# A change to a kernel

A Trainium2 kernel in raw Bass. Each change is traced through the code before it is run; then its result is given, and at the end why.

## The inputs

From the reference program:

~~~python
kernel_name = 'mk_adj_resnorm_d2_adj_r2_546a28'
_drawn_inputs = setup_inputs
def setup_inputs(seed: int=0):
    np.random.seed(seed)
    _w = jnp.asarray
    def _rec_inputs():
        import jax
        import jax.numpy as jnp
        _gk = jax.random.key(seed)
        x = -0.0004776 + 1.001 * jax.random.normal(jax.random.fold_in(_gk, 1), (1354, 512), jnp.float32)
        _a = jax.random.bernoulli(jax.random.fold_in(_gk, 2), 0.00295421, (1354, 1354))
        _a = jnp.logical_or(_a, jnp.eye(1354, dtype=bool))
        _af = _a.astype(jnp.float32)
        adj = _af
        return (x, adj)
    x, adj = _rec_inputs()
    def _L0_gnn_setup():
        import jax, jax.numpy as jnp
        import numpy as np
        N, H, E, HEADS = (1500, 512, 10000, 8)
        DK = H // HEADS
        key = jax.random.key(seed)
        k1, k2, k3, k4 = jax.random.split(key, 4)
        inst_feature = jax.random.normal(k1, (N, H), dtype=jnp.float32)
        rel_pair_index = jax.random.randint(k2, (E, 2), 0, N, dtype=jnp.int64)
        agg = jnp.zeros((N, N), dtype=jnp.float32)
        agg = agg.at[rel_pair_index[:, 0], rel_pair_index[:, 1]].set(1.0)
        agg = agg.at[jnp.arange(N), jnp.arange(N)].set(1.0)
        std = float(np.sqrt(2.0 / (H + DK)))
        Wq = jax.random.normal(k3, (H, H), dtype=jnp.float32) * std
        Wk = jax.random.normal(k4, (H, H), dtype=jnp.float32) * std
        bq = jnp.zeros((H,), dtype=jnp.float32)
        bk = jnp.zeros((H,), dtype=jnp.float32)
        return {'inst_feature': inst_feature, 'aggregator_matrix': agg, 'rel_pair_index': rel_pair_index, 'Wq': Wq, 'bq': bq, 'Wk': Wk, 'bk': bk}
    _L0_gnn_all = _L0_gnn_setup()
    _L0_gnn_in = {k: v for k, v in _L0_gnn_all.items() if k in ('rel_pair_index', 'Wq', 'bq', 'Wk', 'bk')}
    del _L0_gnn_all
    def _L1_gnn_setup():
        import jax, jax.numpy as jnp
        import numpy as np
        N = 4096
        IN_FEATURES = 512
        OUT_FEATURES = 512
        key = jax.random.key(seed)
        k_x, k_adj, k_w, k_b = jax.random.split(key, 4)
        x = jax.random.normal(k_x, (N, IN_FEATURES), dtype=jnp.float32)
        adj = jax.random.uniform(k_adj, (N, N), dtype=jnp.float32)
        stdv = 1.0 / np.sqrt(OUT_FEATURES)
        weight = jax.random.uniform(k_w, (IN_FEATURES, OUT_FEATURES), dtype=jnp.float32, minval=-stdv, maxval=stdv)
        bias = jax.random.uniform(k_b, (OUT_FEATURES,), dtype=jnp.float32, minval=-stdv, maxval=stdv)
        return {'x': x, 'adj': adj, 'weight': weight, 'bias': bias}
    _L1_gnn_all = _L1_gnn_setup()
    _L1_gnn_in = {k: v for k, v in _L1_gnn_all.items() if k in ('weight', 'bias')}
    del _L1_gnn_all
    return {'x': x, 'adj': adj, 'L0_gnn_rel_pair_index': _L0_gnn_in['rel_pair_index'], 'L0_gnn_Wq': _L0_gnn_in['Wq'], 'L0_gnn_bq': _L0_gnn_in['bq'], 'L0_gnn_Wk': _L0_gnn_in['Wk'], 'L0_gnn_bk': _L0_gnn_in['bk'], 'L1_gnn_weight': _L1_gnn_in['weight'], 'L1_gnn_bias': _L1_gnn_in['bias']}
def setup_inputs(seed=0):
    import zlib
    import numpy as np
    out = dict(_drawn_inputs(seed))
    spreads = {'L0_gnn_bq': (0.0, 2.0), 'L0_gnn_bk': (0.0, 2.0)}
    factors = {'L0_gnn_Wq': 40.394, 'L0_gnn_Wk': 46.139, 'L1_gnn_bias': 3.95}
    for name, (base, spread) in spreads.items():
        noise = np.random.default_rng([zlib.crc32(name.encode()), seed]).standard_normal(out[name].shape)
        drawn = base * np.exp(spread * noise) if base else spread * noise
        out[name] = jnp.asarray(drawn.astype(out[name].dtype))
    for name, factor in factors.items():
        out[name] = (out[name] * factor).astype(out[name].dtype)
    return out
~~~

## The kernel

This version passes the check below. Parts that the changes do not touch are left out, as marked.

~~~python
import numpy as np
import concourse.bass as bass
from concourse import mybir
from contextlib import ExitStack
N = 1354
H = 512
E = 10000
HEADS = 8
DK = H // HEADS
P = 128
T = (N + P - 1) // P
LAST = N - (T - 1) * P
EVEN = LAST // 16 * 16
FIRST_BLOCKS = 5
NP = T * P
KF = H // P
EP = 125
EC = E // EP
SLOTS = 64
TOP = 8
LOOKED = 44
LEFT = EC - LOOKED
EB = 4
LOOKS = (LEFT + EB - 1) // EB
HOT_PARTS = 3
WORDS_BEFORE = {2: (2,), 3: (3, 4), 4: (5, 6), 5: (7, 8), 6: (9, 10)}
FOLDS_AFTER = {0: (2,), 2: (3, 4), 3: (5, 6), 4: (7, 8), 5: (9, 10)}
COEFS_AFTER = {1: (2, 3), 2: (3, 5), 3: (5, 7), 4: (7, 9), 5: (9, 11)}
MIDDLE = 6
LOOKS_WITHIN = {T - 4: (0, 1), T - 3: (2, 3), T - 2: (4, 5), T - 1: (6, 7)}
LOOKS_IN_MIX = {2: 8}
SELECTS_IN_SUMS = 6
SELECTS_IN_MIX = {5: (6, 7)}
LOOKED_FIRST = LOOKED - 4
BIAS_ROW = SLOTS - 1
EARLY = 3
SPANS = [(0, 512), (512, 1024), (1024, N)]
UNITS = KF * len(SPANS)
HALF = H // 2
BIASES = 2 * KF
OUTS = 6
STAGES = 3
RING = 8
YS = 4
GW = H + 2
XS = 64.0
WS = 256.0
TINY = float(np.float32(1e-7))
A0 = float(np.float32(np.exp(-1e-7)))
EPS = 1e-5
FAR = 4096.0
GONE = -1e30
def resnorm_graph(nc, x, adj, pairs, pairs_left, bq, bk, w1, b1, adj_t, wq_t, wk_t, adj_diag, out):
    f32, f16, i32 = mybir.dt.float32, mybir.dt.float16, mybir.dt.int32
    i16, u8 = mybir.dt.int16, mybir.dt.uint8
    ALU, ACT, AX = mybir.AluOpType, mybir.ActivationFunctionType, mybir.AxisListType
    width = [P] * (T - 1) + [LAST]
    with ExitStack() as ctx:
        def sb(name, shape, dt=f32):
            return ctx.enter_context(nc.sbuf_tensor(name, shape, dt))
        def sem(name):
            return ctx.enter_context(nc.semaphore(name))
        row_dram = nc.dram_tensor("row_dram", [LEFT * EP], f16, kind="Internal").ap()
        col_dram = nc.dram_tensor("col_dram", [LEFT * EP], u8, kind="Internal").ap()
        x1_dram = nc.dram_tensor("x1_dram", [N, H], f32, kind="Internal").ap()
        sums_dram = nc.dram_tensor("sums_dram", [NP, GW], f32, kind="Internal").ap()
        adjT_dram = nc.dram_tensor("adjT_dram", [NP, NP], f16, kind="Internal").ap()
        live_map = nc.dram_tensor("live_map", [N, N], f32, kind="Internal").ap()
        live_flat = live_map.rearrange("i (j o) -> (i j) o", o=1)
        adj_flat = adj.rearrange("i (j o) -> (i j) o", o=1)
# ... lines 71 to 73 left out
        adjT = sb("adjT", [P, T, NP], f16)
        stage = sb("stage", [P, STAGES, NP])
        flat_stage = stage[:, :, :].rearrange("p r n -> p (r n)")
        w1_raw = flat_stage[:, 0:KF * H].rearrange("p (k o) -> p k o", k=KF)
        counts = sb("counts", [P, T, 2])
        wraw = sb("wraw", [P, 3 * KF * H])
        wT = sb("wT", [P, 2, KF, H])
# ... lines 81 to 89 left out
        stackL = sb("stackL", [P, NP], f16)
# ... lines 91 to 102 left out
        earlier = sb("earlier", [P, SLOTS])
# ... lines 104 to 116 left out
        ed_idx = sb("ed_idx", [P, EC], i32)
# ... lines 118 to 136 left out
        seen = sb("seen", [P, TOP])
# ... lines 138 to 140 left out
        pos_all = ed_cand[0:EP]
        slot = sb("slot", [P, 16])
        slot_i = sb("slot_i", [P, 2], i32)
        cols_i = sb("cols_i", [P, 1], i32)
        new_row_i = sb("new_row_i", [P, 1], i32)
        beyond = sb("beyond", [P, 1])
        count_i = sb("count_i", [P, 1], i32)
        raw = wraw[:, :]
        at = 0
        def take(n):
            nonlocal at
            at += n
            return raw[:, at - n:at]
        EXTRA = SLOTS + 3
        xsub, xobj, spread, same, keq, vsame, small = map(take, (H, H, H, P, SLOTS, P, 80))
# ... lines 156 to 176 left out
        tr = [ctx.enter_context(nc.psum_tensor(f"tr{i}", [P, 512], f32)) for i in range(3)]
        tr16 = [b[:, :].bitcast(f16) for b in tr]
        acc = [ctx.enter_context(nc.psum_tensor(f"acc{i}", [P, 512], f32)) for i in range(5)]
        WORD, PRE, TOT, MANY, CMP = 0, EC, EC + TOP, EC + 2 * TOP, EC + 2 * TOP + 4
        edges_loaded, left_loaded, w1_loaded, wq_loaded, wk_loaded, bias_loaded = map(sem, ("edges_loaded", "left_loaded", "w1_loaded", "wq_loaded", "wk_loaded", "bias_loaded"))
        x_loaded = [sem(f"x_loaded{i}") for i in range(T)]
        adj_loaded = [sem(f"adj_loaded{i}") for i in range(RING)]
        diag_loaded, counts_stored, idx_ready, edges_looked_up = map(sem, ("diag_loaded", "counts_stored", "idx_ready", "edges_looked_up"))
        last_looked_up = sem("last_looked_up")
        row_stored, col_stored, row_spread, col_spread = map(sem, ("row_stored", "col_stored", "row_spread", "col_spread"))
        adjT_stored = [sem(f"adjT_stored{i}") for i in range(2)]
        y_stored = [sem(f"y_stored{i}") for i in range(YS)]
        pad_zeroed, consts, slot_consts, late_consts, bit_eye_ready = map(sem, ("pad_zeroed", "consts", "slot_consts", "late_consts", "bit_eye_ready"))
        dve_step, pool_step, edges_split = map(sem, ("dve_step", "pool_step", "edges_split"))
        x_hi, x_lo, w1_hi, w1_lo = map(sem, ("x_hi", "x_lo", "w1_hi", "w1_lo"))
        adj_cast, words_done, words_folded, table_ready = map(sem, ("adj_cast", "words_done", "words_folded", "table_ready"))
# ... lines 193 to 200 left out
        spread_ready, subs_spread, same_ready = map(sem, ("spread_ready", "subs_spread", "same_ready"))
        xsub_T, xobj_T, xsT_ready, xoT_ready, q_done, k_done = map(sem, ("xsub_T", "xobj_T", "xsT_ready", "xoT_ready", "q_done", "k_done"))
        cols_in, scores_ready, scores_spread = map(sem, ("cols_in", "scores_ready", "scores_spread"))
        live_done, exps_in, exps_done, shares_ready, mixed = map(sem, ("live_done", "exps_in", "exps_done", "shares_ready", "mixed"))
        qk_read, change_ready, change_T, dT_hi, dT_lo = map(sem, ("qk_read", "change_ready", "change_T", "dT_hi", "dT_lo"))
        dS_done, right_hi, right_lo = map(sem, ("dS_done", "right_hi", "right_lo"))
        cols_idx_ready, beyond_ready, x1_stored, new_rows_ready, new_rows_in = map(sem, ("cols_idx_ready", "beyond_ready", "x1_stored", "new_rows_ready", "new_rows_in"))
        bias_row_loaded, bias_split, biased, ones_laid, based, out_done, z_ready, z_moments, z_root = map(sem, ("bias_row_loaded", "bias_split", "biased", "ones_laid", "based", "out_done", "z_ready", "z_moments", "z_root"))
        z_stats, z_normed, z_half_normed = map(sem, ("z_stats", "z_normed", "z_half_normed"))
        map_clear, map_idx_ready, map_zeroed, map_marked = map(sem, ("map_clear", "map_idx_ready", "map_zeroed", "map_marked"))
# ... lines 211 to 214 left out
        def adj_room(t):
            n = t % RING
            if n < STAGES:
                return stage[:, n, :]
            if n < 2 * STAGES:
                return wraw[:, (n - STAGES) * NP:(n - STAGES + 1) * NP]
            return wT[:, :, :, :].rearrange("p n k o -> p (n k o)")[:, (n - 2 * STAGES) * NP:(n - 2 * STAGES + 1) * NP]
        def rows(ap2d, t):
            return ap2d[t * P:t * P + width[t], :]
        KEYS = 1
        KEY_TURNS = 5
        ROWS = KEYS + T * KEY_TURNS
        HEAD_TURNS = 4
        TAIL = 5 + HEADS * HEAD_TURNS
        ROW_TURNS = TAIL + 9
        HALVES = ROWS + T * ROW_TURNS
        MIX = HALVES + 1
        MIX_TURNS = 2
        FINISHED = MIX + KF * MIX_TURNS
        ROW_STEPS = 8 + HEADS * 11 + 3 + 3
        def overflow(eng):
            eng.wait_ge(count_ready, 1)
            return eng.If(eng.value_load(count_i[0:1, 0:1], min_val=0, max_val=E) > 1)
# ... lines 238 to 250 left out
        def general_pool(pool):
            pool.wait_ge(map_idx_ready, 1)
            pool.wait_ge(map_zeroed, 16 * T)
            for c in range(EC):
                nc.gpsimd.indirect_dma_start(
                    out=live_flat, out_offset=bass.IndirectOffsetOnAxis(ap=ed_idx[0:EP, c:c + 1], axis=0),
                    in_=ones[0:EP, 0:1], in_offset=None, bounds_check=N * N - 1, oob_is_err=False).then_inc(map_marked, 16)
                pool.wait_ge(map_marked, 16 * (c + 1))
            pool.wait_ge(turn, FINISHED)
# ... lines 260 to 314 left out
        def general_act(act):
            A = nc.scalar
# ... lines 317 to 346 left out
        def general_dve(dve):
            V = nc.vector
# ... lines 349 to 351 left out
            def step(ins):
                nonlocal k
                k += 1
                ins.then_inc(general_step, 1)
                dve.wait_ge(general_step, base + k)
            dve.wait_ge(based, EARLY)
            dve.wait_ge(late_consts, 4)
            for t in range(T):
                dve.wait_ge(x_loaded[t], 32 if t < T - 1 else 64)
            dve.wait_ge(counts_stored, 16)
            for b in range(YS):
                dve.wait_ge(y_stored[b], 16 * len(range(b, T, YS)))
            step(V.tensor_scalar(pos_all, ed_ok[0:EP], -float(N * N), float(N * N), ALU.mult, ALU.add))
            step(V.tensor_tensor(pos_all, pos_all, ed_lin[0:EP], ALU.add))
            V.tensor_copy(ed_idx[0:EP], pos_all).then_inc(map_idx_ready, 1)
            V.memset(d_adj, 0.0).then_inc(map_clear, 1)
            V.memset(d_live, 0.0).then_inc(turn, 1)
# ... lines 369 to 448 left out
        def out_bank(t):
            return (acc[3], tr[1], acc[2], acc[4], acc[0], acc[1])[t % OUTS]
        def last_bank(half):
            return (out_bank(T - 1), tr[0])[half]
        def sum_bank(i):
            return (acc[0], acc[1], tr[2])[i % 3]
        def mix_bank(u):
            return acc[(2, 4, 0, 1)[u % 4]]
        def y4(t):
            return (y if t % 4 < 2 else xd)[:, t % 2, :]
        def edge_slice(n):
            return slice(n * EB * EP, min((n + 1) * EB, LEFT) * EP)
        @block.sync
        def _(sp):
            sp.dma_start(ed_i[0:EP], pairs.rearrange("(p c) two -> p c two", p=EP)).then_inc(edges_loaded, 16)
            def load_adj(t):
                if t >= RING:
                    sp.wait_ge(adj_cast, t - RING + 1)
                if t == 0:
                    sp.dma_start(adj_room(t)[:, 0:FIRST_BLOCKS * P], adj_t[t][:, 0:FIRST_BLOCKS * P]).then_inc(first_loaded, 16)
                    load_x(0)
                    sp.dma_start(adj_room(t)[:, FIRST_BLOCKS * P:NP], adj_t[t][:, FIRST_BLOCKS * P:NP]).then_inc(adj_loaded[t % RING], 16)
                    return
                sp.dma_start(adj_room(t), adj_t[t]).then_inc(adj_loaded[t % RING], 16)
            def load_x(t):
                if t < T - 1:
                    sp.dma_start(x_sb[:, t, :], rows(x, t)).then_inc(x_loaded[t], 16)
                    return
                sp.wait_ge(pad_zeroed, 1)
                for a, b in ((0, EVEN), (EVEN, LAST)):
                    sp.dma_start(x_sb[a:b, t, :], x[t * P + a:t * P + b, :]).then_inc(x_loaded[t], 16)
            load_adj(0)
            for t in range(1, 3):
                load_x(t)
            sp.dma_start(left_i, pairs_left).then_inc(left_loaded, 16)
            load_adj(1)
            for t in range(3, T):
                load_x(t)
            for t in range(2, T):
                load_adj(t)
            sp.dma_start(bias_row[:, :], b1.rearrange("(o h) -> o h", o=1)).then_inc(bias_row_loaded, 16)
            for n, b in enumerate((bq, bk)):
                for k in range(KF):
                    sp.dma_start(bias_col[:, n, k:k + 1], b[k * P:(k + 1) * P].rearrange("(p o) -> p o", o=1)).then_inc(bias_loaded, 16)
            sp.wait_ge(adj_cast, T)
            sp.dma_start(w1_raw, w1.rearrange("(k p) o -> p k o", p=P)).then_inc(w1_loaded, 16)
            sp.wait_ge(edges_looked_up, 16 * LOOKED_FIRST)
            for k in range(T):
                if k >= 2:
                    sp.wait_ge(adjT_stored[k % 2], 16 * (k // 2))
                sp.dma_start(adjT_dram[k * P:(k + 1) * P, :], adjT[:, k, :]).then_inc(adjT_stored[k % 2], 16)
            sp.dma_start(wT[:, 0], wq_t.rearrange("(k p) o -> p k o", p=P)).then_inc(wq_loaded, 16)
            sp.dma_start(wT[:, 1], wk_t.rearrange("(k p) o -> p k o", p=P)).then_inc(wk_loaded, 16)
            sp.wait_ge(bias_split, 2)
            for half in range(2):
                bias_at = 64 * half + BIAS_ROW
                sp.dma_start(stackR[bias_at:bias_at + 1, 1, :], bias_hl[:, half, :]).then_inc(biased, 16)
            sp.wait_ge(x1_lo, T)
            sp.wait_ge(new_rows_in, 16)
            for t in range(T - 1):
                sp.dma_start(x_sb[:, t, :], rows(x1_dram, t)).then_inc(x_loaded[t], 16)
# ... lines 510 to 523 left out
        def _(pool):
# ... lines 525 to 529 left out
            nc.gpsimd.memset(ident[:], 0.0).then_inc(pool_step, 1)
            pool.wait_ge(pool_step, 3)
            nc.gpsimd.affine_select(out=ident16[:], in_=ones16[:], compare_op=ALU.is_equal, fill=0.0,
                                    base=0, pattern=[[-1, P]], channel_multiplier=1).then_inc(consts, 1)
            for k in range(T):
                nc.gpsimd.memset(power[:, k:k + 1], float(2 ** k)).then_inc(consts, 1)
            nc.gpsimd.memset(bit_eye[:, :, P:P + 1], 1.0).then_inc(consts, 1)
            nc.gpsimd.iota(row_no[:], pattern=[[P, T]], base=0, channel_multiplier=1,
                           allow_small_or_imprecise_dtypes=True).then_inc(consts, 1)
            nc.gpsimd.affine_select(out=ident[:], in_=ident[:], compare_op=ALU.not_equal, fill=1.0,
                                    base=0, pattern=[[-1, P]], channel_multiplier=1).then_inc(slot_consts, 1)
            nc.gpsimd.affine_select(out=below16[:], in_=ones16[:], compare_op=ALU.is_gt, fill=0.0,
                                    base=0, pattern=[[1, P]], channel_multiplier=-1).then_inc(slot_consts, 1)
            nc.gpsimd.iota(slot_of[:].rearrange("p (a b) -> p a b", a=2), pattern=[[0, 2], [1, SLOTS]], base=0, channel_multiplier=0,
                           allow_small_or_imprecise_dtypes=True).then_inc(slot_consts, 1)
            nc.gpsimd.memset(beyond[:], 0.0).then_inc(beyond_ready, 1)
            for half in range(2):
                pool.wait_ge(beyond_ready, 1 + half)
                nc.gpsimd.affine_select(out=beyond[:], in_=beyond[:], compare_op=ALU.not_equal, fill=FAR,
                                        base=-(64 * half + BIAS_ROW), pattern=[[0, 1]], channel_multiplier=1).then_inc(beyond_ready, 1)
            pool.wait_ge(idx_ready, 1)
            for c in range(LOOKED):
                nc.gpsimd.indirect_dma_start(
                    out=ed_adj[0:EP, c:c + 1], out_offset=None, in_=adj_flat,
                    in_offset=bass.IndirectOffsetOnAxis(ap=ed_idx[0:EP, c:c + 1], axis=0)).then_inc(edges_looked_up if c < LOOKED_FIRST else last_looked_up, 16)
            nc.gpsimd.memset(earlier[:], 1.0).then_inc(late_consts, 1)
            pool.wait_ge(edges_looked_up, 16 * LOOKED_FIRST)
            pool.wait_ge(last_looked_up, 16 * (LOOKED - LOOKED_FIRST))
            for half in range(2):
                pool.wait_ge(late_consts, 1 + half)
                part = earlier[64 * half:64 * half + 64, :]
                nc.gpsimd.affine_select(out=part, in_=part, compare_op=ALU.is_gt, fill=0.0,
                                        base=0, pattern=[[-1, SLOTS]], channel_multiplier=1).then_inc(late_consts, 1)
            pool.wait_ge(late_consts, 3)
            nc.gpsimd.iota(col_no[:], pattern=[[1, NP]], base=0, channel_multiplier=0,
                           allow_small_or_imprecise_dtypes=True).then_inc(late_consts, 1)
            nc.gpsimd.memset(stackL[:, :], 1.0).then_inc(ones_laid, 1)
            pool.wait_ge(top_ready, 1)
            for c in range(TOP):
                nc.gpsimd.indirect_dma_start(
                    out=found[0:EP, c:c + 1], out_offset=None, in_=adj_flat,
                    in_offset=bass.IndirectOffsetOnAxis(ap=top_i[0:EP, 3, c:c + 1], axis=0)).then_inc(top_found, 16)
            pool.wait_ge(slot_idx_ready, 1)
            nc.gpsimd.indirect_dma_start(
                out=xobj, out_offset=None, in_=x,
                in_offset=bass.IndirectOffsetOnAxis(ap=slot_i[:, 1:2], axis=0)).then_inc(xobj_in, 16)
            nc.gpsimd.indirect_dma_start(
                out=xsub, out_offset=None, in_=x,
                in_offset=bass.IndirectOffsetOnAxis(ap=slot_i[:, 0:1], axis=0)).then_inc(xsub_in, 16)
            pool.wait_ge(counts_stored, 16)
            for b in range(YS):
                pool.wait_ge(y_stored[b], 16 * len(range(b, T, YS)))
            nc.gpsimd.indirect_dma_start(
                out=gsub, out_offset=None, in_=sums_dram,
                in_offset=bass.IndirectOffsetOnAxis(ap=slot_i[:, 0:1], axis=0)).then_inc(gsub_in, 16)
            pool.wait_ge(ones_laid, 1)
            pool.wait_ge(cols_idx_ready, 1)
            for b in range(2):
                pool.wait_ge(adjT_stored[b], 16 * len(range(b, T, 2)))
            nc.gpsimd.indirect_dma_start(
                out=stackL[:, :], out_offset=None, in_=adjT_dram,
                in_offset=bass.IndirectOffsetOnAxis(ap=cols_i[:, 0:1], axis=0), bounds_check=NP - 1, oob_is_err=False).then_inc(cols_in, 16)
            pool.wait_ge(x1_stored, 16 * T)
            pool.wait_ge(new_rows_ready, 2)
            nc.gpsimd.indirect_dma_start(
                out=x1_dram, out_offset=bass.IndirectOffsetOnAxis(ap=new_row_i[0:BIAS_ROW, 0:1], axis=0),
                in_=q[0:BIAS_ROW], in_offset=None, bounds_check=N - 1, oob_is_err=False).then_inc(new_rows_in, 16)
            for rows_in in (xsub_in, xobj_in, cols_in, gsub_in, new_rows_in):
                pool.wait_ge(rows_in, 16)
            with overflow(pool):
                general_pool(pool)
        @block.scalar
        def _(act):
            def cast_adj(t):
                blocks = adj_room(t).rearrange("p (k i) -> p k i", k=T)
                if t == 0:
                    act.wait_ge(first_loaded, 16)
                    nc.scalar.copy(adjT[:, 0:FIRST_BLOCKS, 0:P], blocks[:, 0:FIRST_BLOCKS]).then_inc(first_cast, 1)
                    high_x(0)
                    act.wait_ge(adj_loaded[0], 16)
                    nc.scalar.copy(adjT[:, FIRST_BLOCKS:T, 0:P], blocks[:, FIRST_BLOCKS:T]).then_inc(adj_cast, 1)
                else:
                    act.wait_ge(adj_loaded[t % RING], 16 * (t // RING + 1))
                    nc.scalar.copy(adjT[:, :, t * P:(t + 1) * P], blocks).then_inc(adj_cast, 1)
            def root(s, floor):
                return nc.scalar.activation(s[:, 10:11], s[:, 7:8], ACT.Sqrt, bias=floor)
            def high_x(t):
                act.wait_ge(x_loaded[t], 16 if t < T - 1 else 32)
                nc.scalar.mul(xs[:, 0, t, :], x_sb[:, t, :], XS).then_inc(x_hi, 1)
            act.dma_start(aii_all, adj_diag).then_inc(diag_loaded, 16)
            act.wait_ge(consts, 1)
            nc.scalar.activation(table_loader[:, 0:1], eps[:], ACT.Sqrt)
            act.wait_ge(consts, 2)
            for k in range(T):
                nc.scalar.mul(bit_eye[:, k, 0:P], ident16[:], float(2 ** k)).then_inc(bit_eye_ready, 1)
            cast_adj(0)
            for t in range(1, 3):
                high_x(t)
            cast_adj(1)
            for t in range(3, T):
                high_x(t)
# ... lines 631 to 655 left out
            def mix_high(u):
                i, j = SPANS[u // KF]
                act.wait_ge(mix_done, u + 1)
                nc.scalar.mul(mix[:, 0, u % KF, i:j], mix_bank(u)[:, 0:j - i], 1.0 / XS).then_inc(mix_hi, 1)
# ... lines 660 to 706 left out
        def _(dve):
            steps = 0
            def step(ins):
                nonlocal steps
                steps += 1
                ins.then_inc(dve_step, 1)
                dve.wait_ge(dve_step, steps)
            V = nc.vector
# ... lines 715 to 726 left out
            def edge_keys():
                step(V.tensor_tensor(eok, e[:, :, 0], e[:, :, 1], ALU.not_equal))
                step(V.tensor_tensor(eok, eok, ein, ALU.mult))
                step(V.scalar_tensor_tensor(ed_key[0:EP], e[:, :, 0], 2048.0, e[:, :, 1], ALU.mult, ALU.add))
                step(V.scalar_tensor_tensor(ed_key[0:EP], ed_key[0:EP], 1.0, eok, ALU.add, ALU.mult))
            def split_left():
                dve.wait_ge(left_loaded, 16)
                step(V.tensor_copy(left, left_i))
                step(V.tensor_scalar(left_n.bitcast(f32), left, 0.0, float(N), ALU.is_lt, ALU.mult))
                step(V.tensor_tensor(left, left, left_n.bitcast(f32), ALU.add))
                step(V.tensor_copy(left_n, left))
                step(V.tensor_scalar(left_n, left_n, P - 1, None, ALU.bitwise_and))
                V.tensor_copy(row16[:], left_n[:, :, 0]).then_inc(edges_split, 1)
                V.tensor_copy(col8[:], left_n[:, :, 1]).then_inc(edges_split, 1)
            def edge_bits():
                whole, block_no = ed_n[0:EP, LOOKED:EC], ed_block[0:EP, LOOKED:EC]
                step(V.tensor_copy(whole, e[:, LOOKED:EC, 1]))
                step(V.tensor_scalar(block_no, whole, 7, 15, ALU.logical_shift_right, ALU.bitwise_and))
                step(V.tensor_scalar(block_no, block_no, 127, 1 << 23, ALU.add, ALU.mult))
                step(V.tensor_copy(ed_bit[0:EP, LOOKED:EC], block_no.bitcast(f32)))
            def split_x(t):
                dve.wait_ge(x_hi, t + 1)
                V.scalar_tensor_tensor(xs[:, 1, t, :], x_sb[:, t, :], XS, xs[:, 0, t, :],
                                       ALU.mult, ALU.subtract).then_inc(x_lo, 1)
            def fold(i):
                bank, new = tr[i % 2], fold_in[:, i % 2, :]
                dve.wait_ge(words_done, i + 1)
                V.scalar_tensor_tensor(counts[:, i, 0:1], bank[:, P:P + 1], XS, two_c0[:, i:i + 1], ALU.mult, ALU.add).then_inc(dve_step, 1)
                (V.scalar_tensor_tensor(folded[:] if i == 0 else new, ident16[:], diag_bit[:, i:i + 1], bank[:, 0:P], ALU.mult, ALU.add)
                 ).then_inc(words_folded, 1)
                if i:
                    dve.wait_ge(words_folded, i + 1)
                    V.tensor_tensor(folded[:], folded[:], new, ALU.bitwise_or).then_inc(dve_step, 1)
                nonlocal steps
                steps += 2 if i else 1
            def coefs(first, last):
                dve.wait_ge(dve_step, steps)
                col = slice(first, last)
                step(V.reciprocal(gain[:, col], counts[:, col, 0]))
                step(V.tensor_tensor(inv[:, col], gain[:, col], neg_c0[:, col], ALU.mult))
                step(V.tensor_scalar(inv[:, col], inv[:, col], 1.0, None, ALU.add))
                V.scalar_tensor_tensor(eps_row[:, col], inv[:, col], EPS, inv[:, col], ALU.mult, ALU.mult).then_inc(coefs_ready, last - first)
            def moments(s, v):
                step(V.bn_stats(s[:, 0:6], v))
                return V.bn_aggr(s[:, 6:8], s[:, 0:6])
            def scale_shift(s):
                step(V.reciprocal(s[:, 8:9], s[:, 10:11]))
                return V.tensor_scalar(s[:, 9:10], s[:, 6:7], -1.0, s[:, 8:9], ALU.mult, ALU.mult)
            def hot_part(n):
                a, b = LEFT * EP * n // HOT_PARTS, LEFT * EP * (n + 1) // HOT_PARTS
                dve.wait_ge(row_spread, 16)
                V.tensor_scalar(hot[:, a:b], hot[:, a:b], row_no[:, 0:1], None, ALU.is_equal).then_inc(hot_ready, 1)
            def pick(n):
                dve.wait_ge(looked, n + 1)
                dve.wait_ge(col_spread, 16)
                part, bank = edge_slice(n), tr[n % 2]
                V.scalar_tensor_tensor(hot[:, part], cols[:, part], row_no[:, 0:1], bank[:, 0:part.stop - part.start],
                                       ALU.is_equal, ALU.mult).then_inc(picked, 1)
            def mix_low(u):
                i, j = SPANS[u // KF]
                dve.wait_ge(mix_hi, u + 1)
                V.scalar_tensor_tensor(mix[:, 1, u % KF, i:j], mix_bank(u)[:, 0:j - i], 1.0 / XS, mix[:, 0, u % KF, i:j],
                                       ALU.mult, ALU.subtract).then_inc(mix_lo, 1)
# ... lines 790 to 795 left out
            step(V.tensor_scalar(neg_c0, aii_all, XS, -XS / A0, ALU.mult, ALU.add))
            step(V.tensor_scalar(two_c0, neg_c0, -2.0, None, ALU.mult))
            step(V.scalar_tensor_tensor(diag_bit, aii_all, -1.0, power, ALU.mult, ALU.mult))
            split_left()
            for t in range(3, 9):
                split_x(t)
            fold(0)
            for t in range(9, T):
                split_x(t)
            coefs(0, 1)
            fold(1)
            coefs(1, 2)
            edge_bits()
            edge_keys()
            def add_sums(i):
                dve.wait_ge(sums_done, i + 1)
                dve.wait_ge(coefs_ready, i + 1)
                if i >= YS:
                    dve.wait_ge(x1_ready, i - YS + 1)
                    dve.wait_ge(y_stored[i % YS], 16 * (i // YS))
                V.scalar_tensor_tensor(y4(i), sum_bank(i)[:, :], gain[:, i:i + 1], x_sb[:, i, :],
                                       ALU.mult, ALU.add).then_inc(y_ready, 1)
                dve.wait_ge(y_ready, i + 1)
                if i >= 2:
                    dve.wait_ge(x1_ready, i - 1)
                moments(st[:, i % 2], y4(i)).then_inc(moments_ready, 1)
            def scale_shift_of(i):
                dve.wait_ge(root_ready, i + 1)
                scale_shift(st[:, i % 2]).then_inc(stats_ready, 1)
            def low_x1(i):
                dve.wait_ge(x1_hi, i + 1)
                V.scalar_tensor_tensor(x1s[:, 1, i, :], x_sb[:, i, :], XS, x1s[:, 0, i, :],
                                       ALU.mult, ALU.subtract).then_inc(x1_lo, 1)
# ... lines 829 to 855 left out
            step(V.tensor_copy(word, acc[3][0:EP, WORD:WORD + LEFT]))
            step(V.tensor_tensor(word, word, bit, ALU.bitwise_and))
            step(V.scalar_tensor_tensor(cand[:, LOOKED:EC], word, 0.0, ekey[:, LOOKED:EC], ALU.is_gt, ALU.mult))
            dve.wait_ge(edges_looked_up, 16 * LOOKED_FIRST)
            dve.wait_ge(last_looked_up, 16 * (LOOKED - LOOKED_FIRST))
            step(V.scalar_tensor_tensor(cand[:, 0:LOOKED], ed_adj[0:EP], 1.0, ekey[:, 0:LOOKED], ALU.is_equal, ALU.mult))
            step(V.max(best, cand))
            step(V.tensor_copy(ti[:, 0], best))
# ... lines 864 to 893 left out
            dve.wait_ge(compacted, 1)
            step(V.tensor_copy(slot[:, 0:3], acc[3][:, CMP:CMP + 3]))
            V.tensor_copy(slot_i[:], slot[:, 0:2]).then_inc(slot_idx_ready, 1)
            dve.wait_ge(beyond_ready, 3)
            V.tensor_tensor(cols_i[:], slot[:, 0:1], beyond[:], ALU.add).then_inc(cols_idx_ready, 1)
            step(V.scalar_tensor_tensor(total[:], acc[3][:, MANY:MANY + 1], 2.0 * SLOTS, seen[:, TOP - 1:TOP], ALU.mult, ALU.add))
            V.tensor_scalar(count_i[:], total[:], float(E), None, ALU.min).then_inc(count_ready, 1)
            step(V.tensor_scalar(fits, total[:], 1.0, None, ALU.is_le))
# ... lines 902 to 1026 left out
            def finish_stats(t):
                dve.wait_ge(z_root, t + 1)
                scale_shift(st[:, t % 2]).then_inc(z_stats, 1)
# ... lines 1030 to 1062 left out
        def _(pe):
            mm = nc.tensor.matmul
            def keep_warm(n):
                for _ in range(n):
                    mm(tr[2][:, 0:P], ones16[:], ones16[:], start=True, stop=True)
            def words(t):
                pe.wait_ge(adj_cast, t + 1)
                if t >= 2:
                    pe.wait_ge(words_folded, t - 1)
                for k in range(T):
                    last = mm(tr[t % 2][:, 0:P + 1], adjT[:, k, t * P:(t + 1) * P], bit_eye[:, k, :], start=(k == 0), stop=(k == T - 1))
                last.then_inc(words_done, 1)
            def sum_neighbours(i, ks):
                for k in ks:
                    if i == 0:
                        pe.wait_ge(x_lo, k + 1)
                    for half in range(2):
                        last = mm(sum_bank(i)[:, :], adjT[0:width[k], k, i * P:(i + 1) * P], xs[0:width[k], half, k, :],
                                  start=(k == 0 and half == 0), stop=(k == T - 1 and half == 1))
                    if k == T - 1:
                        last.then_inc(sums_done, 1)
            def look(n):
                part = edge_slice(n)
                if n == 0:
                    pe.wait_ge(words_folded, T)
                    pe.wait_ge(table_ready, 1)
                pe.wait_ge(hot_ready, -(-part.stop * HOT_PARTS // (LEFT * EP)))
                if n >= 2:
                    pe.wait_ge(picked, n - 1)
                mm(tr[n % 2][:, 0:part.stop - part.start], table[:], hot[:, part], start=True, stop=True).then_inc(looked, 1)
            def select(n):
                pe.wait_ge(picked, n + 1)
                for c in range(n * EB, min((n + 1) * EB, LEFT)):
                    last = mm(acc[3][0:EP, WORD + c:WORD + c + 1], hot[:, c * EP:(c + 1) * EP], ones16[:, 0:1], start=True, stop=True)
                if n == LOOKS - 1:
                    last.then_inc(selected, 1)
# ... lines 1099 to 1174 left out
            def project(bank, n, rows_T):
                for o in range(KF):
                    for k in range(KF):
                        last = mm(bank[:, o * SLOTS:(o + 1) * SLOTS], wT[:, n, k, o * P:(o + 1) * P],
                                  rows_T[:, k * SLOTS:(k + 1) * SLOTS], start=(k == 0), stop=(k == KF - 1))
                return last
# ... lines 1181 to 1211 left out
            mix_rows(126, UNITS * T)
            def base(bank, t, columns):
                for k in range(KF):
                    for n, (a, b) in enumerate(((0, 0), (0, 1), (1, 0))):
                        last = mm(bank, mix[:, a, k, t * P:(t + 1) * P], whl[:, b, k, columns], start=(k == 0 and n == 0), stop=False)
                return last
            def correct(bank, t, columns):
                if t == 0:
                    pe.wait_ge(cols_in, 16)
                    pe.wait_ge(right_hi, 2)
                    pe.wait_ge(right_lo, 1)
                    pe.wait_ge(biased, 32)
                mm(bank, stackL[:, t * P:(t + 1) * P], stackR[:, 1, columns], start=False, stop=True).then_inc(out_done, 1)
            everything = slice(0, H)
            for t in range(EARLY):
                pe.wait_ge(mix_lo, (4, 4, 9)[t])
                base(out_bank(t)[:, :], t, everything).then_inc(based, 1)
            with overflow(pe):
                general_pe(pe, base)
# ... lines 1231 to 1240 left out
                columns = slice(half * HALF, (half + 1) * HALF)
                base(last_bank(half)[:, 0:HALF], T - 1, columns)
                correct(last_bank(half)[:, 0:HALF], T - 1, columns)
_INS = ['x', 'adj', 'L0_gnn_rel_pair_index', 'pairs_left', 'L0_gnn_bq', 'L0_gnn_bk', 'L1_gnn_weight', 'L1_gnn_bias', 'adj_T', 'L0_gnn_Wq_T', 'L0_gnn_Wk_T', 'adj_diag']
def lay_out(inputs):
    laid = dict(inputs)
    adj = np.asarray(inputs["adj"])
    padded = np.zeros((NP, NP), adj.dtype)
    padded[:N, :N] = adj
    laid["adj_T"] = padded.reshape(T, P, T, P).transpose(0, 3, 2, 1).reshape(T, P, NP)
    pairs = np.asarray(inputs["L0_gnn_rel_pair_index"])
    laid["pairs_left"] = pairs.reshape(EP, EC, 2)[:, LOOKED:].transpose(1, 0, 2)
    laid["adj_diag"] = np.diagonal(padded).reshape(T, P).T
    for name in ("L0_gnn_Wq", "L0_gnn_Wk"):
        laid[name + "_T"] = np.asarray(inputs[name]).T
    return laid
def kernel(**inputs):
# ... lines 1258 to 1264 left out
    for name in _INS:
        a = _np.ascontiguousarray(inputs[name])
        arrays[f"in_{name}"] = a
        args.append(nc.dram_tensor(f"in_{name}", a.shape, _mybir.dt.from_np(a.dtype), kind="ExternalInput").ap())
    args.append(nc.dram_tensor("out_0", (N, H), _mybir.dt.float32, kind="ExternalOutput").ap())
# ... lines 1270 to 1273 left out
~~~

## The check

Each version is built for the chip and then run in the instruction-level simulator with its race detector on. The run must end, and the outputs must be finite and agree with the reference within bounds. A version can fail by a data race, a semaphore race, a deadlock, NaN or inf, wrong values, a read of memory that it has not written, or a refusal by the build. The simulator fills memory that was never written with NaN and refuses most reads of bytes that still belong to an earlier tile. The race detector takes semaphore waits and drains, with what follows from them, as order. Queue order serves between TensorE's matmuls and transposes, except in the row-tile case below; on another engine it does not order a compute instruction's write after an earlier compute instruction's read, whatever the distance. It also counts as data races, when nothing orders them, two engines on one PSUM bank and 32-partition quadrant, reads included; two matmuls from different row tiles of one tiling mode into one bank and quadrant; and two Pool instructions in which different Q7 cores both read or both write the same 16 partitions, the cores being counted from each operand's start partition. A wait on an engine's compute instruction covers its earlier compute instructions. Most reads of SBUF or PSUM bytes last written under another tensor's name are refused, padding included.

## Change 1, to the kernel above

~~~diff
--- before.py
+++ after.py
@@ -31,7 +31,6 @@
 LOOKS_IN_MIX = {2: 8}
 SELECTS_IN_SUMS = 6
 SELECTS_IN_MIX = {5: (6, 7)}
-LOOKED_FIRST = LOOKED - 4
 BIAS_ROW = SLOTS - 1
 EARLY = 3
 SPANS = [(0, 512), (512, 1024), (1024, N)]
@@ -50,7 +49,7 @@
 EPS = 1e-5
 FAR = 4096.0
 GONE = -1e30
-def resnorm_graph(nc, x, adj, pairs, pairs_left, bq, bk, w1, b1, adj_t, wq_t, wk_t, adj_diag, out):
+def resnorm_graph(nc, x, adj, pairs, pairs_left, bq, bk, w1, b1, adj_t, wq_t, wk_t, adj_diag, adj_t_rows, out):
     f32, f16, i32 = mybir.dt.float32, mybir.dt.float16, mybir.dt.int32
     i16, u8 = mybir.dt.int16, mybir.dt.uint8
     ALU, ACT, AX = mybir.AluOpType, mybir.ActivationFunctionType, mybir.AxisListType
@@ -64,7 +63,6 @@
         col_dram = nc.dram_tensor("col_dram", [LEFT * EP], u8, kind="Internal").ap()
         x1_dram = nc.dram_tensor("x1_dram", [N, H], f32, kind="Internal").ap()
         sums_dram = nc.dram_tensor("sums_dram", [NP, GW], f32, kind="Internal").ap()
-        adjT_dram = nc.dram_tensor("adjT_dram", [NP, NP], f16, kind="Internal").ap()
         live_map = nc.dram_tensor("live_map", [N, N], f32, kind="Internal").ap()
         live_flat = live_map.rearrange("i (j o) -> (i j) o", o=1)
         adj_flat = adj.rearrange("i (j o) -> (i j) o", o=1)
@@ -74,6 +72,7 @@
         adjT = sb("adjT", [P, T, NP], f16)
         stage = sb("stage", [P, STAGES, NP])
         flat_stage = stage[:, :, :].rearrange("p r n -> p (r n)")
+        slot_cols = stage[:, STAGES - 1, :]
         w1_raw = flat_stage[:, 0:KF * H].rearrange("p (k o) -> p k o", k=KF)
         counts = sb("counts", [P, T, 2])
         wraw = sb("wraw", [P, 3 * KF * H])
@@ -141,9 +140,7 @@
         pos_all = ed_cand[0:EP]
         slot = sb("slot", [P, 16])
         slot_i = sb("slot_i", [P, 2], i32)
-        cols_i = sb("cols_i", [P, 1], i32)
         new_row_i = sb("new_row_i", [P, 1], i32)
-        beyond = sb("beyond", [P, 1])
         count_i = sb("count_i", [P, 1], i32)
         raw = wraw[:, :]
         at = 0
@@ -182,9 +179,7 @@
         x_loaded = [sem(f"x_loaded{i}") for i in range(T)]
         adj_loaded = [sem(f"adj_loaded{i}") for i in range(RING)]
         diag_loaded, counts_stored, idx_ready, edges_looked_up = map(sem, ("diag_loaded", "counts_stored", "idx_ready", "edges_looked_up"))
-        last_looked_up = sem("last_looked_up")
         row_stored, col_stored, row_spread, col_spread = map(sem, ("row_stored", "col_stored", "row_spread", "col_spread"))
-        adjT_stored = [sem(f"adjT_stored{i}") for i in range(2)]
         y_stored = [sem(f"y_stored{i}") for i in range(YS)]
         pad_zeroed, consts, slot_consts, late_consts, bit_eye_ready = map(sem, ("pad_zeroed", "consts", "slot_consts", "late_consts", "bit_eye_ready"))
         dve_step, pool_step, edges_split = map(sem, ("dve_step", "pool_step", "edges_split"))
@@ -201,10 +196,11 @@
         spread_ready, subs_spread, same_ready = map(sem, ("spread_ready", "subs_spread", "same_ready"))
         xsub_T, xobj_T, xsT_ready, xoT_ready, q_done, k_done = map(sem, ("xsub_T", "xobj_T", "xsT_ready", "xoT_ready", "q_done", "k_done"))
         cols_in, scores_ready, scores_spread = map(sem, ("cols_in", "scores_ready", "scores_spread"))
+        cols_laid = sem("cols_laid")
         live_done, exps_in, exps_done, shares_ready, mixed = map(sem, ("live_done", "exps_in", "exps_done", "shares_ready", "mixed"))
         qk_read, change_ready, change_T, dT_hi, dT_lo = map(sem, ("qk_read", "change_ready", "change_T", "dT_hi", "dT_lo"))
         dS_done, right_hi, right_lo = map(sem, ("dS_done", "right_hi", "right_lo"))
-        cols_idx_ready, beyond_ready, x1_stored, new_rows_ready, new_rows_in = map(sem, ("cols_idx_ready", "beyond_ready", "x1_stored", "new_rows_ready", "new_rows_in"))
+        x1_stored, new_rows_ready, new_rows_in = map(sem, ("x1_stored", "new_rows_ready", "new_rows_in"))
         bias_row_loaded, bias_split, biased, ones_laid, based, out_done, z_ready, z_moments, z_root = map(sem, ("bias_row_loaded", "bias_split", "biased", "ones_laid", "based", "out_done", "z_ready", "z_moments", "z_root"))
         z_stats, z_normed, z_half_normed = map(sem, ("z_stats", "z_normed", "z_half_normed"))
         map_clear, map_idx_ready, map_zeroed, map_marked = map(sem, ("map_clear", "map_idx_ready", "map_zeroed", "map_marked"))
@@ -355,6 +351,7 @@
                 ins.then_inc(general_step, 1)
                 dve.wait_ge(general_step, base + k)
             dve.wait_ge(based, EARLY)
+            dve.wait_ge(cols_laid, 2)
             dve.wait_ge(late_consts, 4)
             for t in range(T):
                 dve.wait_ge(x_loaded[t], 32 if t < T - 1 else 64)
@@ -467,6 +464,7 @@
                 if t == 0:
                     sp.dma_start(adj_room(t)[:, 0:FIRST_BLOCKS * P], adj_t[t][:, 0:FIRST_BLOCKS * P]).then_inc(first_loaded, 16)
                     load_x(0)
+                    load_x(1)
                     sp.dma_start(adj_room(t)[:, FIRST_BLOCKS * P:NP], adj_t[t][:, FIRST_BLOCKS * P:NP]).then_inc(adj_loaded[t % RING], 16)
                     return
                 sp.dma_start(adj_room(t), adj_t[t]).then_inc(adj_loaded[t % RING], 16)
@@ -478,8 +476,7 @@
                 for a, b in ((0, EVEN), (EVEN, LAST)):
                     sp.dma_start(x_sb[a:b, t, :], x[t * P + a:t * P + b, :]).then_inc(x_loaded[t], 16)
             load_adj(0)
-            for t in range(1, 3):
-                load_x(t)
+            load_x(2)
             sp.dma_start(left_i, pairs_left).then_inc(left_loaded, 16)
             load_adj(1)
             for t in range(3, T):
@@ -492,11 +489,6 @@
                     sp.dma_start(bias_col[:, n, k:k + 1], b[k * P:(k + 1) * P].rearrange("(p o) -> p o", o=1)).then_inc(bias_loaded, 16)
             sp.wait_ge(adj_cast, T)
             sp.dma_start(w1_raw, w1.rearrange("(k p) o -> p k o", p=P)).then_inc(w1_loaded, 16)
-            sp.wait_ge(edges_looked_up, 16 * LOOKED_FIRST)
-            for k in range(T):
-                if k >= 2:
-                    sp.wait_ge(adjT_stored[k % 2], 16 * (k // 2))
-                sp.dma_start(adjT_dram[k * P:(k + 1) * P, :], adjT[:, k, :]).then_inc(adjT_stored[k % 2], 16)
             sp.dma_start(wT[:, 0], wq_t.rearrange("(k p) o -> p k o", p=P)).then_inc(wq_loaded, 16)
             sp.dma_start(wT[:, 1], wk_t.rearrange("(k p) o -> p k o", p=P)).then_inc(wk_loaded, 16)
             sp.wait_ge(bias_split, 2)
@@ -542,19 +534,13 @@
                                     base=0, pattern=[[1, P]], channel_multiplier=-1).then_inc(slot_consts, 1)
             nc.gpsimd.iota(slot_of[:].rearrange("p (a b) -> p a b", a=2), pattern=[[0, 2], [1, SLOTS]], base=0, channel_multiplier=0,
                            allow_small_or_imprecise_dtypes=True).then_inc(slot_consts, 1)
-            nc.gpsimd.memset(beyond[:], 0.0).then_inc(beyond_ready, 1)
-            for half in range(2):
-                pool.wait_ge(beyond_ready, 1 + half)
-                nc.gpsimd.affine_select(out=beyond[:], in_=beyond[:], compare_op=ALU.not_equal, fill=FAR,
-                                        base=-(64 * half + BIAS_ROW), pattern=[[0, 1]], channel_multiplier=1).then_inc(beyond_ready, 1)
             pool.wait_ge(idx_ready, 1)
             for c in range(LOOKED):
                 nc.gpsimd.indirect_dma_start(
                     out=ed_adj[0:EP, c:c + 1], out_offset=None, in_=adj_flat,
-                    in_offset=bass.IndirectOffsetOnAxis(ap=ed_idx[0:EP, c:c + 1], axis=0)).then_inc(edges_looked_up if c < LOOKED_FIRST else last_looked_up, 16)
+                    in_offset=bass.IndirectOffsetOnAxis(ap=ed_idx[0:EP, c:c + 1], axis=0)).then_inc(edges_looked_up, 16)
             nc.gpsimd.memset(earlier[:], 1.0).then_inc(late_consts, 1)
-            pool.wait_ge(edges_looked_up, 16 * LOOKED_FIRST)
-            pool.wait_ge(last_looked_up, 16 * (LOOKED - LOOKED_FIRST))
+            pool.wait_ge(edges_looked_up, 16 * LOOKED)
             for half in range(2):
                 pool.wait_ge(late_consts, 1 + half)
                 part = earlier[64 * half:64 * half + 64, :]
@@ -583,12 +569,14 @@
                 out=gsub, out_offset=None, in_=sums_dram,
                 in_offset=bass.IndirectOffsetOnAxis(ap=slot_i[:, 0:1], axis=0)).then_inc(gsub_in, 16)
             pool.wait_ge(ones_laid, 1)
-            pool.wait_ge(cols_idx_ready, 1)
-            for b in range(2):
-                pool.wait_ge(adjT_stored[b], 16 * len(range(b, T, 2)))
+            pool.wait_ge(adj_cast, T)
             nc.gpsimd.indirect_dma_start(
-                out=stackL[:, :], out_offset=None, in_=adjT_dram,
-                in_offset=bass.IndirectOffsetOnAxis(ap=cols_i[:, 0:1], axis=0), bounds_check=NP - 1, oob_is_err=False).then_inc(cols_in, 16)
+                out=slot_cols, out_offset=None, in_=adj_t_rows,
+                in_offset=bass.IndirectOffsetOnAxis(ap=slot_i[:, 0:1], axis=0)).then_inc(cols_in, 16)
+            pool.wait_ge(cols_in, 16)
+            for half in range(2):
+                slots = slice(64 * half, 64 * half + BIAS_ROW)
+                nc.gpsimd.tensor_copy(stackL[slots, :], slot_cols[slots]).then_inc(cols_laid, 1)
             pool.wait_ge(x1_stored, 16 * T)
             pool.wait_ge(new_rows_ready, 2)
             nc.gpsimd.indirect_dma_start(
@@ -606,6 +594,7 @@
                     act.wait_ge(first_loaded, 16)
                     nc.scalar.copy(adjT[:, 0:FIRST_BLOCKS, 0:P], blocks[:, 0:FIRST_BLOCKS]).then_inc(first_cast, 1)
                     high_x(0)
+                    high_x(1)
                     act.wait_ge(adj_loaded[0], 16)
                     nc.scalar.copy(adjT[:, FIRST_BLOCKS:T, 0:P], blocks[:, FIRST_BLOCKS:T]).then_inc(adj_cast, 1)
                 else:
@@ -623,8 +612,7 @@
             for k in range(T):
                 nc.scalar.mul(bit_eye[:, k, 0:P], ident16[:], float(2 ** k)).then_inc(bit_eye_ready, 1)
             cast_adj(0)
-            for t in range(1, 3):
-                high_x(t)
+            high_x(2)
             cast_adj(1)
             for t in range(3, T):
                 high_x(t)
@@ -796,12 +784,12 @@
             step(V.tensor_scalar(neg_c0, aii_all, XS, -XS / A0, ALU.mult, ALU.add))
             step(V.tensor_scalar(two_c0, neg_c0, -2.0, None, ALU.mult))
             step(V.scalar_tensor_tensor(diag_bit, aii_all, -1.0, power, ALU.mult, ALU.mult))
+            for t in range(3, 8):
+                split_x(t)
             split_left()
-            for t in range(3, 9):
+            for t in range(8, T):
                 split_x(t)
             fold(0)
-            for t in range(9, T):
-                split_x(t)
             coefs(0, 1)
             fold(1)
             coefs(1, 2)
@@ -856,8 +844,7 @@
             step(V.tensor_copy(word, acc[3][0:EP, WORD:WORD + LEFT]))
             step(V.tensor_tensor(word, word, bit, ALU.bitwise_and))
             step(V.scalar_tensor_tensor(cand[:, LOOKED:EC], word, 0.0, ekey[:, LOOKED:EC], ALU.is_gt, ALU.mult))
-            dve.wait_ge(edges_looked_up, 16 * LOOKED_FIRST)
-            dve.wait_ge(last_looked_up, 16 * (LOOKED - LOOKED_FIRST))
+            dve.wait_ge(edges_looked_up, 16 * LOOKED)
             step(V.scalar_tensor_tensor(cand[:, 0:LOOKED], ed_adj[0:EP], 1.0, ekey[:, 0:LOOKED], ALU.is_equal, ALU.mult))
             step(V.max(best, cand))
             step(V.tensor_copy(ti[:, 0], best))
@@ -894,8 +881,6 @@
             dve.wait_ge(compacted, 1)
             step(V.tensor_copy(slot[:, 0:3], acc[3][:, CMP:CMP + 3]))
             V.tensor_copy(slot_i[:], slot[:, 0:2]).then_inc(slot_idx_ready, 1)
-            dve.wait_ge(beyond_ready, 3)
-            V.tensor_tensor(cols_i[:], slot[:, 0:1], beyond[:], ALU.add).then_inc(cols_idx_ready, 1)
             step(V.scalar_tensor_tensor(total[:], acc[3][:, MANY:MANY + 1], 2.0 * SLOTS, seen[:, TOP - 1:TOP], ALU.mult, ALU.add))
             V.tensor_scalar(count_i[:], total[:], float(E), None, ALU.min).then_inc(count_ready, 1)
             step(V.tensor_scalar(fits, total[:], 1.0, None, ALU.is_le))
@@ -1217,7 +1202,7 @@
                 return last
             def correct(bank, t, columns):
                 if t == 0:
-                    pe.wait_ge(cols_in, 16)
+                    pe.wait_ge(cols_laid, 2)
                     pe.wait_ge(right_hi, 2)
                     pe.wait_ge(right_lo, 1)
                     pe.wait_ge(biased, 32)
@@ -1241,13 +1226,14 @@
                 columns = slice(half * HALF, (half + 1) * HALF)
                 base(last_bank(half)[:, 0:HALF], T - 1, columns)
                 correct(last_bank(half)[:, 0:HALF], T - 1, columns)
-_INS = ['x', 'adj', 'L0_gnn_rel_pair_index', 'pairs_left', 'L0_gnn_bq', 'L0_gnn_bk', 'L1_gnn_weight', 'L1_gnn_bias', 'adj_T', 'L0_gnn_Wq_T', 'L0_gnn_Wk_T', 'adj_diag']
+_INS = ['x', 'adj', 'L0_gnn_rel_pair_index', 'pairs_left', 'L0_gnn_bq', 'L0_gnn_bk', 'L1_gnn_weight', 'L1_gnn_bias', 'adj_T', 'L0_gnn_Wq_T', 'L0_gnn_Wk_T', 'adj_diag', 'adj_T_rows']
 def lay_out(inputs):
     laid = dict(inputs)
     adj = np.asarray(inputs["adj"])
     padded = np.zeros((NP, NP), adj.dtype)
     padded[:N, :N] = adj
     laid["adj_T"] = padded.reshape(T, P, T, P).transpose(0, 3, 2, 1).reshape(T, P, NP)
+    laid["adj_T_rows"] = padded.T[:N]
     pairs = np.asarray(inputs["L0_gnn_rel_pair_index"])
     laid["pairs_left"] = pairs.reshape(EP, EC, 2)[:, LOOKED:].transpose(1, 0, 2)
     laid["adj_diag"] = np.diagonal(padded).reshape(T, P).T
~~~

### Trace

1. The diff, hunk by hunk.
   - `LOOKED_FIRST` goes, and the signature gains `adj_t_rows` before `out`.
   - `adjT_dram` goes, and `slot_cols = stage[:, STAGES - 1, :]` comes in.
   - `cols_i`, `beyond`, `last_looked_up`, `adjT_stored`, `cols_idx_ready` and `beyond_ready` go. `cols_laid` comes in.
   - `general_dve` also waits `cols_laid` at 2.
   - SP loads x tile 1 inside `load_adj(0)`. The eleven `adjT_dram` stores and their waits go.
   - Pool loses the `beyond` work, and its 44 look-ups all increment `edges_looked_up`. It gathers rows of `adj_t_rows` into `slot_cols`, then makes two `tensor_copy` calls into `stackL`.
   - ACT runs `high_x(1)` inside `cast_adj(0)`.
   - DVE moves `split_left`, `split_x(8)` to `split_x(10)` and `fold(0)`, waits for all look-ups, and drops `cols_i`.
   - PE `correct` waits `cols_laid` at 2.
   - `_INS` and `lay_out` gain `adj_T_rows`.

2. Sizes: N=1354, so T=11, LAST=74, NP=1408, LEFT=36, BIAS_ROW=63. `stage` holds 3 * 1408 = 4224 floats a partition.

3. Does `slot_cols` collide with `w1_raw`? `slot_cols` is floats 2816 to 4223. `w1_raw` is `flat_stage[:, 0:KF * H]`, floats 0 to 2047. They are disjoint. Apart from the adjacency rooms (step 4), other aliases of `stage` would be among declarations left out, and the printed lines show none.

4. Does the gather race with the adjacency ring? Room 2 serves t=2 and t=10, since t % 8 = 2. The load of t=10 is waited for by `act.wait_ge(adj_loaded[t % RING], 16 * (t // RING + 1))`, value 32, before its cast. Each t adds one to `adj_cast` (t=0 only on its second part), so 11 means every cast has finished. Pool has `pool.wait_ge(adj_cast, T)` before the gather, which orders both the loads and the cast reads before the new write.

5. Is the gathered row the right one? Formerly `adjT[p, k, t*P+i]` came from `adj_t[t]` as padded[tP+i, kP+p], so DRAM row kP+p was column kP+p of `adj`. Now `padded.T[:N]` row j is padded[:, j]: the same 1408 values, pad zeros included. It is f32 into f32 [128, 1408]. The copy turns it into f16, exact for 0 and 1.

6. Can an index be out of bounds? The gather uses `slot_i[:, 0:1]`, which already indexes `x` with its 1354 rows and no bounds check, on all 128 partitions. The new table has 1354 rows as well. Pool waited for `slot_idx_ready` earlier in its stream, so the index is complete.

7. Are the bias rows kept? Formerly FAR pushed partitions 63 and 127 out of bounds, leaving the memset's ones. Now the slices are 0:63 and 64:127, so partitions 63 and 127 are never copied over. `stackL` keeps 1.0 there, as the bias rows of `stackR` require.

8. Pool-to-Pool order. The memset of `stackL` starts at partition 0, so core 4 wrote partitions 64 to 79; the second copy starts at 64, where the detector counts core 0. Is that ordered? `pool.wait_ge(ones_laid, 1)` stands between. The copies read after `pool.wait_ge(cols_in, 16)`. Between themselves they touch 0 to 62 and 64 to 126, disjoint in reading and in writing. Both operands are SBUF, which GpSimd may access.

9. Is the PE read ordered? Each copy adds one to `cols_laid`; PE waits for 2 before the first `stackL` matmul, at t=0, and later t follow it in the stream. Only these two instructions increment it, so 2 can be met one way only. `general_dve` waits for the same value before its memsets, protecting `slot_cols` reads if its buffers lie over `stage`. The bodies of `general_pe` and `general_sp` are left out.

10. Look-up counts. All 44 transfers give 704 on `edges_looked_up`; Pool and DVE wait for `16 * LOOKED` = 704. Could a partial fill pass? The Trainium skill's DMA page warns of transfers sharing one semaphore, but the wait is for the total, so every share has landed.

11. Removed SP block. With it go the waits on `edges_looked_up` and `adjT_stored`. The next writes are the `wT` loads. `wT` was adjacency rooms 6 and 7, and `sp.wait_ge(adj_cast, T)` still stands before them. Pool's `adjT_stored` waits protected only the removed DRAM tensor. The printed `beyond_ready` and `cols_idx_ready` waits leave together with their increments; no printed waiter lacks its producer.

12. ACT and SP order. SP issues first adj part, x0, x1, rest of adj 0, x2. ACT does `first_cast`, `high_x(0)`, `high_x(1)`, waits `adj_loaded[0]`, then `high_x(2)`. `x_hi` still counts tiles 0, 1, 2 in order, so `split_x(t)` waiting for t+1 remains exact. SP's `load_x(1)` has no wait, hence no cycle.

13. DVE order. `split_x(3..7)` needs `x_hi` up to 8, `split_x(10)` needs 11. ACT reaches those after `cast_adj(1)` through printed lines with no wait on DVE folds or `edges_split`. `load_x(10)` waits for `pad_zeroed`, whose producer is not printed and is not moved. PE `words(2)` waits for `words_folded` 1, later but still reached: `fold(0)` needs only `words_done` 1. No loop appears.

14. Step counts. `split_left` takes five `step` calls, balanced wherever it stands. `fold(0)` adds one to `steps` and increments `dve_step` once; `coefs(0, 1)` waits for that total before reading `counts`. `fold(1)` waits `words_folded` at 2, covering the first write of `folded`. Where `left` and `left_n` live is left out; the printed lines show no overlap with `xs`.

15. Dropped `cols_i` op: after `slot_i`, the next `step` on `total` reads `acc[3]` and `seen`, independent of it. PSUM use is unchanged, and x1 scatter still waits `new_rows_ready` and `x1_stored`.

16. Argument order: `adj_T_rows` is last in `_INS` and `out_0` is appended after it, matching `adj_t_rows, out`. The call itself is left out. SBUF shrinks by a few bytes.

17. Weighing. No printed access is left unordered and no count disagrees. The riskiest new access is the gather into `stage` slot 2, closed by `pool.wait_ge(adj_cast, T)`; next is the overwrite of `stackL`, closed by `ones_laid` and `cols_laid`. What remains is a hidden alias of `stage`, or of the `left` scratch. The forecast is a pass.

Verdict before the run: it passes the check (chance of passing: 82 in 100).

### Result

The version failed with a data race.

~~~text
RaceCondition: Serialization hazard (Pool instruction with Q7 core 0 reading SBUF partitions 64-79 then Pool instruction with Q7 core 4 reading SBUF partitions 64-79): the earlier instruction is Pool instruction #90 and engine Pool is only synchronized with Pool instructions through #76 when the current instruction issues; two Q7 cores both reading, or both writing, the same 16 SBUF partitions at the same time can corrupt data and hang the Pool engine (seen on trn2 hardware). Make the Pool engine wait for the earlier instruction's completion before it issues the current one.
Earlier instruction:
I-430 :  PL TensorCopy out=[dt.float16@stackL_set+90112:[[1408, 63], [1, 1408]]] in=[dt.float32@stage_set+273152:[[4224, 63], [1, 1408]]]  update:S[cols_laid]++1
Current instruction:
I-435 :  PL DMACopy out=[dt.float32@x1_dram_set:[[512, 1354], [1, 512]]] in=[dt.float32@wraw_set+2452:[[6144, 63], [1, 512]], dt.int32@new_row_i_set:[[1, 63], [1, 1]], R[Pool_val_1353_433]] queue=qPoolDynamic mode=Copy oob_is_err=False cce_op=AluOpType.bypass single_packet=False ant_dge_precooked=False  update:S[new_rows_in]+=16
~~~

## Trying a fix

The message pairs Pool instruction #90, I-430, with I-435. I-430 is the second new `tensor_copy`: its offset 90112 is 64 * 1408, so it starts at partition 64 and core 0 reads `stage` partitions 64-79. I-435 is the scatter of `q` into `x1_dram`, for which the detector has core 4 reading 64-79, although its printed operands cover 63 partitions. Pool is synchronized only through #76. Change 1 put the copies there; the waits that follow, `x1_stored` and `new_rows_ready`, do not cover them, and only PE and `general_dve` wait for `cols_laid`. Step 8 checked the copies only against what precedes them. A repair can make Pool wait for both copies before the scatter issues. The second `earlier` select, also starting at 64, already has `late_consts` 3 behind it.

~~~diff
--- before.py
+++ after.py
@@ -578,4 +578,5 @@
                 slots = slice(64 * half, 64 * half + BIAS_ROW)
                 nc.gpsimd.tensor_copy(stackL[slots, :], slot_cols[slots]).then_inc(cols_laid, 1)
+            pool.wait_ge(cols_laid, 2)
             pool.wait_ge(x1_stored, 16 * T)
             pool.wait_ge(new_rows_ready, 2)
~~~

The two copies are the only increments of `cols_laid`, and both are issued before the new wait, so 2 is reached without any other engine and no cycle can form. The wait covers #90 and the Pool compute instructions before it, hence the scatter and all that follows on Pool. It changes no count and no space. What remains is a later fault hidden by this stop, in values or in a left-out alias of `stage`; that risk is modest. Chance of passing: 88 in 100.

The patched version passed the check.

The run confirms that the missing wait was the fault and that no second one lay behind it in this check; the patched version was not run on a chip. The patch cures it by ordering both copies before the scatter. It gives up only the chance to issue the scatter while a copy is still running, and keeps all of change 1. The wait could equally stand just after `pool.wait_ge(new_rows_ready, 2)`.

## Why change 1 failed

The rule is the message's: where two Pool instructions have different Q7 cores both read, or both write, the same 16 partitions, the earlier must be complete before the later issues. Its ground is in the Trainium skill's GPSIMD reference: consecutive Pool instructions are no barrier between the cores. Before the change no copy stood here; a gather wrote straight into `stackL[:, :]`.

The hazard of two cores on the same partitions is real on trn2. On a chip, whether this pair meets it is unclear: the scatter's printed operands cover 63 partitions, and the message does not show which read gives core 4 partitions 64-79.

The trace in hindsight. Step 8 went wrong. It worked out that "the detector counts core 0" for the copy from 64, but compared it only with the earlier memset and the sibling copy, not with the Pool instruction after it. Step 15 reached that instruction, "x1 scatter still waits `new_rows_ready` and `x1_stored`", without asking whether either covers the copies. Step 9 followed `cols_laid` to PE and DVE only. Step 17's "No printed access is left unordered" does not hold.

The printed code gave a warning: the second select on `earlier[64 * half:64 * half + 64, :]` also starts at 64, and Pool waits `pool.wait_ge(late_consts, 3)` before its next instruction. The scatter's operands alone do not show core 4, but the missing wait after an operand starting at 64 was visible.

To carry over. When a change adds a Pool compute instruction, count its Q7 cores from each operand's start partition and compare them with the Pool instructions before and after it, indirect DMAs included. Where different cores both read, or both write, the same 16 partitions, Pool needs a wait that covers the earlier instruction's completion, or an explicit drain, before the later one issues. A wait by PE or DVE on its semaphore does not by itself hold back Pool.
